# A change to a kernel

A Trainium2 kernel in Tile. Each change is traced through the code before it is run; then its result is given, and at the end why.

## The inputs

From the reference program:

~~~python
kernel_name = 'mk_adaln_ffn_d1_seqx_r4_7f282e'
_drawn_inputs = setup_inputs
def setup_inputs(seed: int=0):
    np.random.seed(seed)
    _w = jnp.asarray
    def _rec_inputs():
        import jax
        import jax.numpy as jnp
        _rk = jax.random.key(seed)
        x = -7.109e-05 + 0.9999 * jax.random.normal(jax.random.fold_in(_rk, 1), (32, 64, 1024), jnp.float32)
        _lenS = 64 - jax.random.randint(jax.random.fold_in(_rk, 7), (32,), 0, max(1, 64 // 4) + 1, jnp.int32)
        _lenS2 = 64 - jax.random.randint(jax.random.fold_in(_rk, 8), (32,), 0, max(1, 64 // 4) + 1, jnp.int32)
        itok_B_0_15 = jax.random.randint(jax.random.fold_in(_rk, 11), (32,), 0, 16, jnp.int32)
        return (x, itok_B_0_15)
    x, itok_B_0_15 = _rec_inputs()
    def _L0_cond_setup():
        import jax, jax.numpy as jnp
        import numpy as np
        B, C, T = (64, 64, 1024)
        S, D = (16, 64)
        key = jax.random.key(seed)
        k1, k2, k3 = jax.random.split(key, 3)
        x = jax.random.normal(k1, (B, C, T), dtype=jnp.float32)
        condition = jax.random.randint(k2, (B,), 0, S, dtype=jnp.int64)
        bound = float(np.sqrt(6.0 / C))
        weights = jax.random.uniform(k3, (S, C, D), dtype=jnp.float32, minval=-bound, maxval=bound)
        return {'x': x, 'condition': condition, 'weights': weights}
    _L0_cond_all = _L0_cond_setup()
    _L0_cond_in = {k: v for k, v in _L0_cond_all.items() if k in ('weights',)}
    del _L0_cond_all
    def _L0_ffn_setup():
        import jax, jax.numpy as jnp
        import numpy as np
        B, S, D, F = (4, 512, 1024, 4096)
        key = jax.random.key(seed)
        k = jax.random.split(key, 5)
        scale_in = 1.0 / np.sqrt(D)
        scale_out = 1.0 / np.sqrt(F)
        return {'input': jax.random.normal(k[0], (B, S, D), dtype=jnp.float32), 'inter_w': jax.random.normal(k[1], (D, F), dtype=jnp.float32) * scale_in, 'inter_b': jax.random.normal(k[2], (F,), dtype=jnp.float32) * 0.02, 'output_w': jax.random.normal(k[3], (F, D), dtype=jnp.float32) * scale_out, 'output_b': jax.random.normal(k[4], (D,), dtype=jnp.float32) * 0.02}
    _L0_ffn_all = _L0_ffn_setup()
    _L0_ffn_in = {k: v for k, v in _L0_ffn_all.items() if k in ('inter_w', 'inter_b', 'output_w', 'output_b')}
    del _L0_ffn_all
    return {'x': x, 'itok_B_0_15': itok_B_0_15, 'L0_cond_weights': _L0_cond_in['weights'], 'L0_ffn_inter_w': _L0_ffn_in['inter_w'], 'L0_ffn_inter_b': _L0_ffn_in['inter_b'], 'L0_ffn_output_w': _L0_ffn_in['output_w'], 'L0_ffn_output_b': _L0_ffn_in['output_b']}
def setup_inputs(seed=0):
    import zlib
    import numpy as np
    out = dict(_drawn_inputs(seed))
    spreads = {}
    factors = {'L0_ffn_inter_b': 5.585, 'L0_ffn_output_b': 3.976}
    for name, (base, spread) in spreads.items():
        noise = np.random.default_rng([zlib.crc32(name.encode()), seed]).standard_normal(out[name].shape)
        drawn = base * np.exp(spread * noise) if base else spread * noise
        out[name] = jnp.asarray(drawn.astype(out[name].dtype))
    for name, factor in factors.items():
        out[name] = (out[name] * factor).astype(out[name].dtype)
    return out
~~~

## The kernel

This version passes the check below.

~~~python
from contextlib import ExitStack
import concourse.bass as bass
import concourse.tile as tile
from concourse import mybir
from concourse.bass import ts
from concourse._compat import with_exitstack
F32 = mybir.dt.float32
I32 = mybir.dt.int32
AF = mybir.ActivationFunctionType
ALU = mybir.AluOpType
PSUM = bass.MemoryType.PSUM
@with_exitstack
def kernel_body(
    ctx: ExitStack,
    tc: tile.TileContext,
    x: bass.AP,
    cond: bass.AP,
    cond_w: bass.AP,
    inter_w: bass.AP,
    inter_b: bass.AP,
    output_w: bass.AP,
    output_b: bass.AP,
    out: bass.AP,
):
    nc = tc.nc
    P = 128
    B, C, T = x.shape
    S, _, D = cond_w.shape
    F = inter_w.shape[1]
    assert 2 * C == P and 2 * D == P
    NR = B // 2
    RB = 4
    TB = RB * P
    NTB = NR // RB
    NK = T // P
    FG = 4
    NG = F // (FG * P)
    NH = 512
    NHALF = T // NH
    const = ctx.enter_context(tc.tile_pool(name="const", bufs=1))
    xpool = ctx.enter_context(tc.tile_pool(name="x", bufs=1))
    ypool = ctx.enter_context(tc.tile_pool(name="y", bufs=1))
    w1pool = ctx.enter_context(tc.tile_pool(name="w1", bufs=FG + 1))
    w2pool = ctx.enter_context(tc.tile_pool(name="w2", bufs=FG + 1))
    hpool = ctx.enter_context(tc.tile_pool(name="h", bufs=3))
    ps_y = ctx.enter_context(tc.tile_pool(name="ps_y", bufs=2, space=PSUM))
    ps_h = ctx.enter_context(tc.tile_pool(name="ps_h", bufs=2, space=PSUM))
    ps_o = ctx.enter_context(tc.tile_pool(name="ps_o", bufs=2, space=PSUM))
    cond_sb = const.tile([P, NR], I32, name="cond_sb")
    row_c = const.tile([P, NR], I32, name="row_c")
    rows = const.tile([P, NR], I32, name="rows")
    cond_v = cond.rearrange("(i j) -> j i", j=2)
    for j in range(2):
        half = slice(j * C, (j + 1) * C)
        nc.sync.dma_start(cond_sb[half, :], cond_v[j : j + 1, :].to_broadcast([C, NR]))
        nc.gpsimd.iota(row_c[half, :], [[0, NR]], channel_multiplier=1)
    nc.vector.scalar_tensor_tensor(
        rows, cond_sb, float(C), row_c, op0=ALU.mult, op1=ALU.add
    )
    wsel = const.tile([P, NR, D], F32, name="wsel")
    table = cond_w.rearrange("s c d -> (s c) d")
    for i in range(NR):
        nc.gpsimd.indirect_dma_start(
            out=wsel[:, i, :],
            out_offset=None,
            in_=table,
            in_offset=bass.IndirectOffsetOnAxis(ap=rows[:, i : i + 1], axis=0),
        )
    x_rows = x.rearrange("(i j) c t -> i (j c) t", j=2)
    out_rows = out.rearrange("(i j) c t -> i (j c) t", j=2)
    acc = [xpool.tile([P, T], F32, tag=f"x{i}", name=f"x{i}") for i in range(NR)]
    yT = [ypool.tile([P, NK, TB], F32, tag=f"y{t}", name=f"y{t}") for t in range(NTB)]
    def load_x(tb):
        for i in range(tb * RB, (tb + 1) * RB):
            nc.sync.dma_start(acc[i], x_rows[i])
    w1_v = inter_w.rearrange("(k p) f -> p k f", p=P)
    def load_w1(g):
        tiles = []
        for f in range(g * FG, (g + 1) * FG):
            w = w1pool.tile([P, NK, P], F32, tag="w1", name=f"w1_{f}")
            nc.sync.dma_start(w, w1_v[:, :, ts(f, P)])
            tiles.append(w)
        return tiles
    def load_w2(g):
        tiles = []
        for f in range(g * FG, (g + 1) * FG):
            w = w2pool.tile([P, T], F32, tag="w2", name=f"w2_{f}")
            nc.sync.dma_start(w, output_w[ts(f, P), :])
            tiles.append(w)
        return tiles
    load_x(0)
    w1 = load_w1(0)
    b1 = const.tile([P, F // P], F32, name="b1")
    nc.sync.dma_start(b1, inter_b.rearrange("(f p) -> p f", p=P))
    b2 = const.tile([P, T], F32, name="b2")
    nc.sync.dma_start(b2, output_b[None, :].to_broadcast([P, T]))
    load_x(1)
    w2 = load_w2(0)
    for tb in range(2, NTB):
        load_x(tb)
    def mix(tb):
        for k in range(NK):
            py = ps_y.tile([P, 2, NH], F32, tag="py", name=f"py_{tb}_{k}")
            for r in range(RB):
                i = tb * RB + r
                for j in range(2):
                    half = slice(j * C, (j + 1) * C)
                    nc.tensor.matmul(
                        py[:, j, ts(r, D)],
                        acc[i][half, ts(k, P)],
                        wsel[half, i, :],
                        start=True,
                        stop=True,
                    )
            nc.vector.tensor_copy(
                yT[tb][:, k, :].rearrange("p (r j d) -> p j r d", r=RB, j=2),
                py[:, :, : RB * D].rearrange("p j (r d) -> p j r d", r=RB),
            )
        for i in range(tb * RB, (tb + 1) * RB):
            nc.gpsimd.tensor_add(acc[i], acc[i], b2)
    def hidden(g, tb):
        h = hpool.tile([P, FG, TB], F32, tag="h", name=f"h_{g}_{tb}")
        for f in range(FG):
            ph = ps_h.tile([P, TB], F32, tag="ph", name=f"ph_{g}_{tb}_{f}")
            for k in range(NK):
                nc.tensor.matmul(
                    ph,
                    w1[f][:, k, :],
                    yT[tb][:, k, :],
                    start=(k == 0),
                    stop=(k == NK - 1),
                )
            nc.scalar.activation(
                h[:, f, :],
                ph,
                AF.Gelu_apprx_tanh,
                bias=b1[:, g * FG + f : g * FG + f + 1],
            )
        return h
    def output(g, tb, h, w2):
        for r in range(RB):
            i = tb * RB + r
            for n in range(NHALF):
                po = ps_o.tile([P, NH], F32, tag="po", name=f"po_{g}_{i}_{n}")
                for f in range(FG):
                    nc.tensor.matmul(
                        po,
                        h[:, f, ts(r, P)],
                        w2[f][:, ts(n, NH)],
                        start=(f == 0),
                        stop=(f == FG - 1),
                    )
                a = acc[i][:, ts(n, NH)]
                nc.vector.tensor_tensor(a, po, a, ALU.add)
            if g == NG - 1:
                nc.sync.dma_start(out_rows[i], acc[i])
    pending = None
    for g in range(NG):
        if g > 0:
            w1, w2 = load_w1(g), load_w2(g)
        for tb in range(NTB):
            if g == 0:
                mix(tb)
            h = hidden(g, tb)
            if pending is not None:
                output(*pending)
            pending = (g, tb, h, w2)
    output(*pending)
_INS = [
    "x",
    "itok_B_0_15",
    "L0_cond_weights",
    "L0_ffn_inter_w",
    "L0_ffn_inter_b",
    "L0_ffn_output_w",
    "L0_ffn_output_b",
]
_OUTS = [((32, 64, 1024), "float32")]
def kernel(**inputs):
    import numpy as _np
    import concourse.bacc as _bacc
    import concourse.tile as _tile
    from concourse import mybir as _mybir
    from concourse.bass_utils import run_bass_kernel_spmd as _run
    nc = _bacc.Bacc("TRN2", target_bir_lowering=False, num_devices=1)
    arrays, args = {}, []
    for name in _INS:
        a = _np.ascontiguousarray(inputs[name])
        arrays[f"in_{name}_dram"] = a
        args.append(
            nc.dram_tensor(
                f"in_{name}_dram", a.shape, _mybir.dt.from_np(a.dtype), kind="ExternalInput"
            ).ap()
        )
    for i, (shape, dtype) in enumerate(_OUTS):
        dt = _mybir.dt.from_np(_np.dtype(dtype))
        args.append(nc.dram_tensor(f"out_{i}_dram", shape, dt, kind="ExternalOutput").ap())
    with _tile.TileContext(nc) as tc:
        kernel_body(tc, *args)
    r = _run(nc, [arrays], core_ids=[0])
    got = tuple(r.results[0][f"out_{i}_dram"] for i in range(len(_OUTS)))
    return got[0]
~~~

## The check

Each version is built for the chip and then run in the instruction-level simulator with its race detector on. The run must end, and the outputs must be finite and agree with the reference within bounds. A version can fail by a data race, a semaphore race, a deadlock, NaN or inf, wrong values, a read of memory that it has not written, or a refusal by the build. The simulator fills memory that was never written with NaN and refuses most reads of bytes that still belong to an earlier tile. Tile gives a tile its slot at its first write; tiles of one tag take their slots in the order in which the code first writes them, while other ready work may be reordered; a deadlock over slots is found when the kernel is built. The race detector takes semaphore waits and drains, with what follows from them, as order. Queue order serves between TensorE's matmuls and transposes, except in the row-tile case below; on another engine it does not order a compute instruction's write after an earlier compute instruction's read, whatever the distance. It also counts as data races, when nothing orders them, two engines on one PSUM bank and 32-partition quadrant, reads included; two matmuls from different row tiles of one tiling mode into one bank and quadrant; and two Pool instructions in which different Q7 cores both read or both write the same 16 partitions, the cores being counted from each operand's start partition. A wait on an engine's compute instruction covers its earlier compute instructions. Most reads of SBUF or PSUM bytes last written under another tensor's name are refused, padding included.

## Change 1, to the kernel above

~~~diff
--- before.py
+++ after.py
@@ -36,7 +36,8 @@
     FG = 4
     NG = F // (FG * P)
     NH = 512
-    NHALF = T // NH
+    NW = 256
+    NPART = T // NW
     const = ctx.enter_context(tc.tile_pool(name="const", bufs=1))
     xpool = ctx.enter_context(tc.tile_pool(name="x", bufs=1))
     ypool = ctx.enter_context(tc.tile_pool(name="y", bufs=1))
@@ -140,17 +141,17 @@
     def output(g, tb, h, w2):
         for r in range(RB):
             i = tb * RB + r
-            for n in range(NHALF):
-                po = ps_o.tile([P, NH], F32, tag="po", name=f"po_{g}_{i}_{n}")
+            for n in range(NPART):
+                po = ps_o.tile([P, NW], F32, tag="po", name=f"po_{g}_{i}_{n}")
                 for f in range(FG):
                     nc.tensor.matmul(
                         po,
                         h[:, f, ts(r, P)],
-                        w2[f][:, ts(n, NH)],
+                        w2[f][:, ts(n, NW)],
                         start=(f == 0),
                         stop=(f == FG - 1),
                     )
-                a = acc[i][:, ts(n, NH)]
+                a = acc[i][:, ts(n, NW)]
                 nc.vector.tensor_tensor(a, po, a, ALU.add)
             if g == NG - 1:
                 nc.sync.dma_start(out_rows[i], acc[i])
~~~

### Trace

1. The diff, hunk by hunk.
 - Hunk 1: `NHALF = T // NH` is removed; `NW = 256` and `NPART = T // NW` = 1024 // 256 = 4 are added. `NH = 512` stays.
 - Hunk 2, loop: `for n in range(NPART)` makes 4 trips in place of 2. The tile `po` goes from [128, 512] to [128, 256] F32 under tag "po" of `ps_o` (bufs=2, PSUM).
 - Hunk 2, operands: `w2[f][:, ts(n, NW)]` and `acc[i][:, ts(n, NW)]` become 256-column slices.

2. Is a removed name still used? `NHALF` appeared at its definition and in the loop of `output`; both are replaced. `NH` is still read in `mix`, in `ps_y.tile([P, 2, NH], ...)`, and remains defined. `NW` and `NPART` are local to `kernel_body` and set before the nested `output` is called. No name error arises.

3. Coverage of columns. n=0 gives 0:256, n=1 gives 256:512, n=2 gives 512:768, n=3 gives 768:1024. The four slices tile T=1024 without gap or overlap. Source columns in `w2` and target columns in `acc` use the same n and NW, so each output column receives its own product. For g=0, i=0, the four adds cover row pair 0; for g=7, i=15, the same holds before `nc.sync.dma_start(out_rows[i], acc[i])`, which stands after the n loop. Closed.

4. PSUM space. `py` is 2*512*4 = 4096 bytes, two banks, times 2 bufs = 4 banks. `ph` is 512*4 = 2048 bytes, one bank, times 2 = 2 banks. `po` is now 256*4 = 1024 bytes; PSUM tiles are padded to one bank, so two slots take 2 banks. The total is 8 of 8 banks, as before. Do two `po` tiles share a bank, which would let the PE write one while VectorE reads the other? The padding to a bank separates them, so PE on slot 1 and VectorE on slot 0 touch different banks.

5. Accumulation bits. Each group is f=0..3 with `start=(f == 0)` and `stop=(f == FG - 1)`. The start matmul clears the written bits of the whole 2 KiB bank in its quadrants. Does that clear hit another open group? The bank holds one `po` tile only, and its group is four consecutive matmuls in code order. The scheduler might interleave `hidden` matmuls, but those write `ph` banks. With f=0 the 256 columns are overwritten, f=1..3 add. The unused 1024 bytes of the bank are never read: `nc.vector.tensor_tensor(a, po, a, ALU.add)` reads the whole tile, exactly 256 columns, all written.

6. Matmul shapes. Stationary `h[:, f, ts(r, P)]` is [128, 128], moving is [128, 256], output [128, 256]. All 128 partitions contract, one row tile, output at most 512 columns and within a bank. Types are F32 on both sides. Legal. The K=64 matmuls of `mix` at partitions 0 and 64 write `py[:, 0]` and `py[:, 1]`, which are separate 2 KiB banks; `NH` is unchanged, so that separation holds.

7. VectorE add. `a` is [128, 256] in SBUF, `po` [128, 256] in PSUM: one PSUM input, equal shapes, output identical to the SBUF input at the same addresses, elementwise. All start at partition 0. The in-place access covers the same elements in the same order.

8. Slot rotation. There are 8*16*4 = 512 `po` tiles against 256 before. Tile m takes slot m mod 2 and needs the release of tile m-2, which follows that tile's VectorE add. That add needs `acc[i]`: its DMA, the `mix` reads of `acc[i]`, and `nc.gpsimd.tensor_add(acc[i], acc[i], b2)`. At the first trip, `output(0, 0, h, w2)` is called after `mix(1)` and `hidden(0, 1)`; `mix(0)` and its b2 adds were emitted earlier and need no `po` slot. No cycle forms. `h` tiles: bufs=3, with at most the pending and the new one live in code order. Last trip, `output(7, 3, ...)`, waits only on earlier releases.

9. The w2 pool. bufs=5, four tiles per group. At g=1, `load_w2(1)` is written before `output(0, 3, ..., w2)` executes with the old tiles; the first new tile fits slot 5, the others await releases by `output(0, 3)`. Does the sync queue then stall something that output needs? Group-0 w1 tiles are used up by `hidden(0, 3)`, so `load_w1(1)` proceeds. `hidden(1, 0)` needs only w1 and yT, all emitted ahead of the w2 loads, and `output(0, 3)` needs loaded w2 tiles. The release of each w2 tile now follows the n=3 matmul of r=3 instead of n=1, still within the same `output`. The waits end.

10. Dependencies across halves of `acc`. The gpsimd add writes all of `acc[i]`; four VectorE adds each overlap it and are ordered by Tile's tracking. The final DMA reads all 1024 columns and overlaps all four adds. VectorE adds of successive g on one slice are a same-engine read-after-write that Tile also tracks from overlap. The Trainium skill (PSUM) makes bank and quadrant the collision unit; step 4 covers it.

11. Values. Each output element still sums f=0..3 in PSUM and then adds to `acc` per g, so the arithmetic order per element is unchanged. The riskiest new access is the half-filled PSUM bank of `po`, closed by `po = ps_o.tile([P, NW], ...)` with bank padding and the full-width read of `po`. No fault was found; the forecast is that the version passes, with more matmul and VectorE instructions.

Verdict before the run: it passes the check (chance of passing: 96 in 100).

### Result

The version passed the check. It also gave the right result on a Trainium2 chip.

## Why change 1 passed

A near version failed with a data race:

~~~text
PsumBankConflict: PSUM bank conflict (core 0): PE WRITE(py_0_0_195) and the earlier PE WRITE(py_0_0_195) both use PSUM bank 0, partitions 0-31, and nothing orders them: the earlier instruction is PE instruction #1 and engine PE is only synchronized with PE instructions through #0. PSUM collision: two Tensor Engine matmuls from different row tiles (stationary operands at SBUF partitions 0 and 64, tiling mode 64x128) write the same PSUM bank quadrant (partitions 0-127 and 0-127) without ordering. The PE array runs different row tiles of one tiling mode concurrently; on trn2 this is NRT error 1004 (PSUM_COLLISION) at 4 or more fp32 columns per matmul and silently wrong sums at 1-2 columns.
[cut]
~~~

From that version to this one:

~~~diff
--- before.py
+++ after.py
@@ -36,6 +36,7 @@
     FG = 4
     NG = F // (FG * P)
-    NH = 256
-    NHALF = T // NH
+    NH = 512
+    NW = 256
+    NPART = T // NW
     const = ctx.enter_context(tc.tile_pool(name="const", bufs=1))
     xpool = ctx.enter_context(tc.tile_pool(name="x", bufs=1))
@@ -141,15 +142,15 @@
         for r in range(RB):
             i = tb * RB + r
-            for n in range(NHALF):
-                po = ps_o.tile([P, NH], F32, tag="po", name=f"po_{g}_{i}_{n}")
+            for n in range(NPART):
+                po = ps_o.tile([P, NW], F32, tag="po", name=f"po_{g}_{i}_{n}")
                 for f in range(FG):
                     nc.tensor.matmul(
                         po,
                         h[:, f, ts(r, P)],
-                        w2[f][:, ts(n, NH)],
+                        w2[f][:, ts(n, NW)],
                         start=(f == 0),
                         stop=(f == FG - 1),
                     )
-                a = acc[i][:, ts(n, NH)]
+                a = acc[i][:, ts(n, NW)]
                 nc.vector.tensor_tensor(a, po, a, ALU.add)
             if g == NG - 1:
~~~

The easiest break was in `mix`, outside the output loop. There `acc[i][half, ts(k, P)]` starts at SBUF partition 0 for j=0 and 64 for j=1, so consecutive matmuls sit in different row tiles, and both write all 128 PSUM partitions. What keeps them apart is `py = ps_y.tile([P, 2, NH], F32, ...)` with `NH = 512`: each j plane is 512 × 4 = 2048 bytes, exactly one bank, so `py[:, 0, ...]` and `py[:, 1, ...]` never share one. The change narrows `po` through a new name, `NW = 256`, and leaves `NH` alone.

The near version set `NH = 256` itself. Then a j plane is 1024 bytes and both planes fit in one 2 KiB bank. Its message names exactly that: `py_0_0_195`, bank 0, stationary operands at partitions 0 and 64, the earlier write being PE instruction #1, with PE synchronized only through #0. The deciding rule is in the message and in the Trainium skill (PSUM): different row tiles of one tiling mode must not write one bank and quadrant unordered, and queue order does not help.

The narrowed `po` is safe because PSUM tiles are padded to a bank, each group of four matmuls has a bank to itself, and four 256-column slices cover the 1024 columns.

The trace in hindsight. The forecast was right. Step 6 decided it: it saw the K=64 matmuls at partitions 0 and 64 writing separate 2 KiB banks and that `NH` is unchanged. It did not spell out the row-tile collision that this prevents. Steps 4, 5 and 3 close the narrowed `po`; 4 + 2 + 2 = 8 banks and 8 × 16 × 4 = 512 tiles recount correctly. One statement is false, in step 9: "`hidden(1, 0)` needs only w1 and yT". It also reads `b1` and needs an `h` slot, which as the fifth `h` tile in three slots waits for `output(0, 1)`, written earlier; the conclusion stands. The pass settles the slot doubts of steps 8 and 9 for the build, and the chip run gave the right result.

To carry over. When the width of one matmul output is reduced, check every other PSUM tile shaped by the same constant: where matmuls of different row tiles of one tiling mode write neighbouring planes on the same partition quadrants and nothing orders them, each plane must still have its own 2 KiB bank.
